# A change to a kernel

A Trainium2 kernel in raw Bass. Each change is traced through the code before it is run; then its result is given, and at the end why.

## The inputs

From the reference program:

~~~python
kernel_name = 'mk_adaln_d2_jaxref_r8_7abfa1'
~~~

The reference program's inputs, by name, type and shape:

~~~text
L0_attn_x: float32 [1, 1024, 256]
L0_attn_Wq: float32 [256, 256]
L0_attn_bq: float32 [256]
L0_attn_Wk: float32 [256, 256]
L0_attn_bk: float32 [256]
L0_attn_Wv: float32 [256, 256]
L0_attn_bv: float32 [256]
L0_attn_Wg: float32 [256, 256]
L0_attn_bg: float32 [256]
L0_attn_Wo: float32 [256, 256]
L0_attn_bo: float32 [256]
L0_ffn_gate_W_packed: int32 [2048, 128]
L0_ffn_gate_scales: float32 [2048, 8]
L0_ffn_up_W_packed: int32 [2048, 128]
L0_ffn_up_scales: float32 [2048, 8]
L0_ffn_down_W_packed: int32 [256, 1024]
L0_ffn_down_scales: float32 [256, 64]
L0_c: float32 [1, 256]
L0_wmod: float32 [256, 1536]
L1_attn_Wq: float32 [256, 256]
L1_attn_bq: float32 [256]
L1_attn_Wk: float32 [256, 256]
L1_attn_bk: float32 [256]
L1_attn_Wv: float32 [256, 256]
L1_attn_bv: float32 [256]
L1_attn_Wo: float32 [256, 256]
L1_attn_bo: float32 [256]
L1_ffn_ln1_w: float32 [256]
L1_ffn_ln2_w: float32 [256]
L1_ffn_Wq: float32 [256, 256]
L1_ffn_Wk: float32 [256, 256]
L1_ffn_Wv: float32 [256, 256]
L1_ffn_Wo: float32 [256, 256]
L1_ffn_A: float32 [256, 16]
L1_ffn_B: float32 [16, 1024]
L1_ffn_W_in_base: float32 [1024, 256]
L1_ffn_W_up_base: float32 [1024, 256]
L1_ffn_W_down: float32 [256, 1024]
L1_c: float32 [1, 256]
L1_wmod: float32 [256, 1536]
~~~

## The kernel

This version passes the check below. Parts that the changes do not touch are left out, as marked.

~~~python
from contextlib import ExitStack
import numpy as np
import concourse.bass as bass
from concourse import mybir
ALU = mybir.AluOpType
ACT = mybir.ActivationFunctionType
AX = mybir.AxisListType.X
F32 = mybir.dt.float32
F32R = mybir.dt.float32r
BF16 = mybir.dt.bfloat16
I32 = mybir.dt.int32
U16 = mybir.dt.uint16
P = 128
T = 1024
D = 256
H = 16
DH = D // H
NT = T // P
KC = D // P
# ... lines 20 to 29 left out
GROUPS = H // 4
BLOCKS = [(g, c) for c in range(NH) for g in range(GROUPS)]
def p1_banks():
    banks = []
    for blk, (g, c) in enumerate(BLOCKS):
        for ch in range(c + 1):
            for qt in range(4 * c, 4 * c + 4):
                w = min(HALF, (qt + 1) * P - ch * HALF)
                k = HALF // w
                for h0 in range(0, 4, k):
                    banks.append((blk, g, c, qt, ch, w, h0, k))
    return banks
BANKS = p1_banks()
# ... lines 43 to 54 left out
def attention_order():
# ... lines 56 to 60 left out
    maxima, outs = [], []
    loaded = [None] * len(BLOCKS)
# ... lines 63 to 66 left out
    def in_ring(what, i, cost):
# ... lines 68 to 70 left out
        order.append((what, i, b, holder[b]))
        holder[b] = (what, i)
        used += 1
        return b
    def ready_score():
        if scores == 2 * len(STEPS):
            return None
        i, half = divmod(scores, 2)
        blk = STEPS[i][0]
        if loaded[blk] is None:
            return None
        t = max(pair_free[half], loaded[blk])
# ... lines 83 to 90 left out
        blk, _, c, kt = STEPS[values]
        return max(ex[(values, 1)] + hop, copied if kt == 0 else 0.0)
    while values < len(STEPS) or maxima or outs:
        choice = []
        ring = freed[used % RING]
        if maxima:
            choice.append((max(maxima[0][0], ring), 0, "rowmax"))
        if outs:
            choice.append((max(outs[0][0], ring), 1, "out"))
        if banks < len(BANKS):
            choice.append((ring, 2, "max"))
        t = ready_value()
        if t is not None:
            choice.append((t, 4, "value"))
        t = ready_score()
        if t is not None:
            choice.append((t, 3, "score"))
        now = [x for x in choice if x[0] <= pe]
        t, _, what = min(now, key=lambda x: x[1]) if now else min(choice)
        pe = max(pe, t)
        if what == "max":
            blk, g, c, qt, ch, w, h0, k = BANKS[banks]
            b = in_ring("max", banks, k * (w / 2.4 + 14 + 58 * (ch == qt // 4)))
            dve = max(dve, pe + hop) + 157 + 1.04 * k * w
            freed[b] = dve + hop
            banks += 1
# ... lines 117 to 129 stand in the diff
            dve = max(dve, pe + hop) + 700
            freed[b] = dve + hop
        elif what == "score":
            i, half = divmod(scores, 2)
            blk, g, c, kt = STEPS[i]
            w = p2_cols(c, kt)[1]
            pe += 2 * (w / 2.4 + 14 + 58 * is_diag(c, kt))
            order.append(("score", i, half))
            act = max(act, pe + hop) + 160 + 1.7 * w
            ex[(i, half)] = act
            pair_free[half] = act + hop
            scores += 1
        else:
            blk, g, c, kt = STEPS[values]
            w = p2_cols(c, kt)[1]
            pe += 4 * w / 2.4 + 130
            order.append(("value", values))
            value_end.append(pe)
            values += 1
            if values == STEPS_END[blk]:
                order.append(("copy", blk))
                act = max(act, pe + hop) + 590
                copied = act + hop
# ... lines 153 to 158 stand in the diff
        def sb(name, shape, dt=F32):
            return ctx.enter_context(nc.sbuf_tensor(name, shape, dt))
        def sem(name):
            return ctx.enter_context(nc.semaphore(name))
        def overlay(*groups):
            made, most, size = [], 0, {F32: 4, F32R: 4, I32: 4, BF16: 2, U16: 2}
            for group in groups:
                with ExitStack() as e:
                    made.append([e.enter_context(nc.sbuf_tensor(*x)) for x in group])
                most = max(most, sum(int(np.prod(x[1][1:])) * size[x[2]] for x in group))
            sb("hold_" + groups[0][0][0], [P, most // 4], F32)
            return made
        x = sb("x", [P, NT, D])
        xn = sb("xn", [P, NT, D])
        y = xn[:, :, :].rearrange("p a b -> p (a b)").rearrange("p (c t) -> p c t", c=KC)
        rest = xn[:, :, :].rearrange("p a b -> p (a b)").rearrange("p (c t) -> p c t", c=4)
        att = xn
        hT = sb("hT", [P, KC, T])
        h_hi = sb("h_hi", [P, KC, T], F32R)
        h_lo = sb("h_lo", [P, KC, T], F32R)
        (w_hi, w_lo), (attT2,), (parts2,) = overlay(
# ... lines 180 to 184 left out
        (wmod0, raw0), (wmod1,), (scale,), (parts, vp), (b_hi, m_hi) = overlay(
# ... lines 186 to 188 left out
            [("parts", [P, 2, 3, T], BF16), ("vp", [P, NT, H, 32], F32)],
            [("b_hi", [P, F1], F32R), ("m_hi", [P, T], F32R)])
        raw = sb("raw", [P, 4, KC, D])
        ((wf_hi, wf_lo, gl, it, it_hi, it_lo, packed, wd, nib, sgn, dbl, r16), (v1, g, qT, km, _, _, cum), (_, nat),
         (qr, kr)) = overlay(
# ... lines 194 to 197 left out
            [("v1", [P, NT, 2, VW], F32), ("g", [P, NT, D], F32), ("qT", [P, KC, T], F32),
             ("km", [P, 2, 2, VW], F32), ("gap", [P, 7168 - 2 * NT * VW - NT * D - KC * T - 4 * VW], F32),
             ("packed_", [P, 3 * F0], I32), ("cum", [P, 4, 2, VW], F32)],
            [("gap2", [P, 7168], F32), ("nat", [P, 3 * F0], F32)],
            [("qr", [P, NH, H, HALF], BF16), ("kr", [P, NH, H, HALF], BF16)])
        nat3 = nat[:, :].rearrange("p (m x) -> p m x", m=3)
        (qk,), (pt,), (parts3,) = overlay([("qk", [P, NT, 2 * D], F32)], [("pt", [P, 4, 2, HALF], F32)],
# ... lines 205 to 207 left out
        def piece(l, n, half):
            if n < 2:
                return parts[:, n, :, half * HALF:(half + 1) * HALF]
            if half == 0:
                return early[:, n - 2, :, :]
            return late[:, n - 2, :, :] if l else parts2[:, n - 2, :, HALF:T]
# ... lines 214 to 220 left out
        rope_c = sb("rope_c", [P, 2, NT, DH])
        rope_s = sb("rope_s", [P, 2, NT, DH])
# ... lines 223 to 231 left out
        stats = sb("stats", [P, NT, 6])
        mv = sb("mv", [P, NT, 2])
        ve = sb("ve", [P, NT])
        sd = sb("sd", [P, NT])
        rs = sb("rs", [P, NT])
        ss = sb("ss", [P, NT])
# ... lines 238 to 258 left out
        bank = [psum[:, i, :] for i in range(8)]
        scr = nc.dram_tensor("parts_scratch", [4, 3, P, T], BF16, kind="Internal").ap()
        names = """ld_x ld_vec ld_wmod0 ld_wmod0b ld_raw0 ld_bias ld_rope ld_packed ld_wmod1
            ld_raw1 ld_raw2 ld_a ld_b
            idz bias_s bias_ok ident_ok spin_ok const_ok vp_ones kr_ones a_rep_ok b_zero
# ... lines 264 to 266 left out
            pj vj v_b g_b rp_t1 rp_t2 rp_add el_ex el_f sg
            q_t q_e kv kmd cu oc cd cr ca att_w
            att_t at_e wo_m ysem bt x_upd
            qt sp_h sp_r sp_m sp_l sp_p qr_ld0 qr_ld1 qr_ld2 qr_ld3 qr_ld4 qr_ld5 qr_ld6 qr_ld7 vp_e
# ... lines 271 to 273 left out
            dq w_sc wf_h wf_l g_m u_m gl_s it_s it_h it_l fdn out_done""".split()
        names += [f"{z}w{i}" for z in "qk" for i in range(4)]
        names += [f"nat{i}" for i in range(FC[1])] + [f"ld_scale{i}" for i in range(4)]
        S = {n: sem(n) for n in names}
        def low_part(l, w):
            return (S["sp_l"], 2 * l + w + 1) if w < 2 else (S["sp_p"], 6 * l + w - 1)
        def split_bank(l, w):
            return w if l == 0 else w % 4
        block = ctx.enter_context(nc.Block())
        @block.sync
        def _(sp):
            def load(dst, src, s):
                sp.dma_start(dst, src).then_inc(S[s], 16)
# ... lines 287 to 298 left out
            load(rope_c[:, :, :, :], a["rope_cos"].rearrange("p (l t d) -> p l t d", l=2, t=NT), "ld_rope")
            load(rope_s[:, :, :, :], a["rope_sin"].rearrange("p (l t d) -> p l t d", l=2, t=NT), "ld_rope")
# ... lines 301 to 329 left out
            def parts_out(l, half, dt):
                for is_k in range(2):
                    w2 = 2 * dt + is_k
                    tok = slice(half * HALF, (half + 1) * HALF)
                    sp.wait_ge(*low_part(l, 4 * half + w2))
                    sp.dma_start(scr[w2, :, :, tok].rearrange("s p t -> p s t"), piece(l, w2, half)).then_inc(S[f"{'qk'[is_k]}w{2 * half + dt}"], 16)
            def spread(l, half, g):
                tok = slice(half * HALF, (half + 1) * HALF)
                heads = slice(4 * (g % 2), 4 * (g % 2) + 4)
                for is_k, dst in enumerate((qr, kr)):
                    sp.wait_ge(S[f"{'qk'[is_k]}w{2 * half + g // 2}"], 16 * (l + 1))
                    for first, part, n in ((0, 0, 3), (3, is_k, 2), (5, 2 * is_k, 1)):
                        src = scr[2 * (g // 2) + is_k, part:part + n].rearrange("s (d h) t -> (s d) h t", d=DH)
                        sp.dma_start(dst[DH * first:DH * (first + n), half, 4 * g:4 * g + 4, :], src[:, heads, tok]
                                     ).then_inc(S[f"qr_ld{4 * half + g}"], 16)
            def row_max(l, blk):
                n = len(BLOCKS) * l + blk
                g, c = BLOCKS[blk]
                sp.wait_ge(S["m_c"], n + 1)
                sp.dma_start(qr[PARTS_ROWS:PARTS_ROWS + 3, c, 4 * g:4 * g + 4, :].rearrange("p h t -> p (h t)"),
                             m3T[0:48, n % 2, :]).then_inc(S[f"m_ld{n % 2}"], 16)
            for l in range(2):
                parts_out(l, 0, 0)
# ... lines 353 to 363 stand in the diff
                spread(l, 1, 1)
                spread(l, 1, 2)
                spread(l, 1, 3)
                for blk in range(3, len(BLOCKS)):
                    row_max(l, blk)
            sp.wait_ge(S["s2"], 2 * 2 * len(STEPS))
            sp.wait_ge(S["p1_s"], 2 * len(BANKS))
            for f in range(FC[1]):
                for m, n in enumerate(["W_in_base", "W_up_base", "W_down"]):
                    load(nat[:, m * F0 + f * D:m * F0 + (f + 1) * D],
                         a[f"L1_ffn_{n}"][f * P:(f + 1) * P, :], f"nat{f}")
            xout = out.rearrange("o (t p) d -> p (o t) d", p=P)
            for v in range(4):
                sp.wait_ge(S["x_upd"], 12 + v + 1)
                sp.dma_start(xout[:, 2 * v:2 * v + 2, :], x[:, 2 * v:2 * v + 2, :]).then_inc(S["out_done"], 16)
            sp.wait_ge(S["out_done"], 64)
        @block.tensor
        def _(pe):
            def mm3(dst, st_hi, st_lo, mv_hi, mv_lo, first, last):
                pe.matmul(dst, st_hi, mv_hi, start=first, stop=False)
                pe.matmul(dst, st_hi, mv_lo, start=False, stop=False)
                return pe.matmul(dst, st_lo, mv_hi, start=False, stop=last)
            def layer_norm(n):
                for u in range(4):
                    half, dt = divmod(u, 2)
# ... lines 389 to 396 left out
            def token_major(t, dst, c0, c1, b0=None):
                for kc in range(KC):
                    m = mm3(dst, h_hi[:, kc, t * P:(t + 1) * P], h_lo[:, kc, t * P:(t + 1) * P],
                            w_hi[:, kc, c0:c1], w_lo[:, kc, c0:c1], kc == 0, kc == KC - 1 and b0 is None)
                if b0 is not None:
                    if b0 == 0 and t == 0:
                        pe.wait_ge(S["spin_ok"], 1)
                        pe.wait_ge(S["bias_ok"], 48)
                    m = pe.matmul(dst, spin[0:3, 0:P], bias[:, b0:b0 + c1 - c0], start=False, stop=True)
                return m
            def attention_transposes(k):
                for u in range(4):
                    half, dt = divmod(u, 2)
# ... lines 410 to 414 left out
            def out_projection(k):
                for u in range(4):
                    half, dt = divmod(u, 2)
# ... lines 418 to 433 left out
            def mlp_in(f, n):
                i, half = divmod(n, 2)
# ... lines 436 to 459 left out
            def mlp_down(f, n):
                i, half = divmod(n, 2)
# ... lines 462 to 492 left out
            for t in range(NT):
# ... lines 494 to 499 left out
                token_major(t, bank[4 + 2 * (t % 2)][:, :], 0, 512, 0).then_inc(S["pj"], 1)
                if t == 0:
                    pe.wait_ge(S["wt_lo"], 4)
                token_major(t, bank[5 + 2 * (t % 2)][:, :], 512, 1024, 512).then_inc(S["vj"], 1)
# ... lines 504 to 509 left out
            def q_transpose(t):
# ... lines 511 to 513 left out
                elif t == 0:
# ... lines 515 to 518 left out
            def kv_pair(t):
# ... lines 520 to 522 left out
                elif t > 1:
# ... lines 524 to 550 left out
            for t in range(NT):
# ... lines 552 to 558 left out
                if t + 1 < NT:
# ... lines 560 to 581 left out
            def project(t):
                pe.wait_ge(S["ln_hl"], 8 + 2 * (t // 4) + 2)
                if t >= 2:
                    pe.wait_ge(S["rp_t2"], 8 + t - 1)
                    pe.wait_ge(S["vp_e"], t - 1)
                token_major(t, bank[4 + 2 * (t % 2)][:, :], 0, 512, 4 * D).then_inc(S["pj"], 1)
                token_major(t, bank[5 + 2 * (t % 2)][:, 0:D], 512, 768).then_inc(S["vj"], 1)
            def spread_transposes(half):
                pe.wait_ge(S["rp_add"], 8 + 4 * half + 4)
                if half:
                    pe.wait_ge(S["vp_e"], 8)
                for w in range(4 * half, 4 * half + 4):
                    dt, is_k = (w // 2) % 2, w % 2
                    for j in range(4):
                        c0 = is_k * D + dt * P
                        m = pe.transpose(bank[split_bank(0, w)][:, j * P:(j + 1) * P], qk[:, 4 * half + j, c0:c0 + P], ident[:, :])
                    m.then_inc(S["qt"], 1)
            for t in range(5):
                project(t)
            spread_transposes(0)
            for t in range(5, 8):
                project(t)
            pe.wait_ge(S["ln_f"], 12)
            idle(8, 0)
# ... lines 606 to 612 stand in the diff
                        return
                    what, i = before
                    if what == "max":
                        pe.wait_ge(S["p1_mx"], len(BANKS) * l + i + 1)
                    elif what == "rowmax":
                        pe.wait_ge(S["m_c"], len(BLOCKS) * l + i + 1)
                    else:
                        pe.wait_ge(S["att_w"], 8 * (l + 1) + i + 1)
                if l == 0:
                    idle(4, 3)
                loaded = []
                for what, i, *at in ORDER:
                    if what == "max":
                        blk, g, c, qt, ch, w, h0, k = BANKS[i]
                        if blk not in loaded:
                            loaded.append(blk)
                            pe.wait_ge(S[f"qr_ld{4 * c + g}"], 16 * 6 * (l + 1))
                        bank_free(at[1])
                        diag = ch == qt // 4
                        for j in range(k):
                            h = 4 * g + h0 + j
                            b = bank[at[0]][:, j * w:(j + 1) * w]
                            m = pe.matmul(b, qr[0:PARTS_ROWS, c, h, (qt - 4 * c) * P:(qt - 4 * c + 1) * P],
                                          kr[0:PARTS_ROWS, ch, h, 0:w], start=True, stop=not diag)
# ... lines 637 to 642 stand in the diff
                        bank_free(at[1])
                        pe.transpose(bank[at[0]][:, :].bitcast(BF16)[0:48, 0:P],
                                     m3[:, n % 2, :, :, :].rearrange("p a b c -> p (a b c)"), identb[:, :]
                                     ).then_inc(S["m_t"], 1)
                    elif what == "score":
                        blk, gp, c, kt = STEPS[i]
                        n = 2 * (len(STEPS) * l + i) + at[0]
                        q0, w = p2_cols(c, kt)
                        if kt == 0 and at[0] == 0:
                            if blk == 0:
                                pe.wait_ge(S["kr_ones"], 4)
                                pe.wait_ge(S["sp_r"], 8 * l + 8)
                            nb = len(BLOCKS) * l + blk
                            pe.wait_ge(S[f"m_ld{nb % 2}"], 16 * (nb // 2 + 1))
                        if i >= 1:
                            pe.wait_ge(S["ex"], n - 1)
                        for j in range(2):
                            h = 4 * gp + 2 * at[0] + j
                            m = pe.matmul(bank[4 + 2 * at[0] + j][:, 0:w], kr[0:PARTS_ROWS + 3, kt // 4, h, (kt % 4) * P:(kt % 4 + 1) * P],
                                          qr[0:PARTS_ROWS + 3, c, h, q0 - c * HALF:HALF], start=True, stop=not is_diag(c, kt))
                            if is_diag(c, kt):
                                m = pe.matmul(bank[4 + 2 * at[0] + j][:, 0:P], tri[:, :], identb[:, :],
                                              start=False, stop=True)
                        m.then_inc(S["s2"], 1)
                    elif what == "value":
                        blk, gp, c, kt = STEPS[i]
# ... lines 669 to 674 stand in the diff
                            m = pe.matmul(bank[3][32 * j:32 * j + 32, q0 - c * HALF:q0 - c * HALF + w],
                                          vp[:, kt, 4 * gp + j, :], pt[:, (n + j // 2) % 4, j % 2, 0:w],
                                          start=kt == 0, stop=kt == 4 * c + 3)
                        m.then_inc(S["pv"], 2)
                    elif what == "out":
                        n = 8 * l + i
                        pe.wait_ge(S["ob"], n + 1)
                        bank_free(at[1])
                        for j in range(4):
                            m = pe.transpose(bank[at[0]][:, j * P:(j + 1) * P], osb[:, n % 2, j * P:(j + 1) * P], ident[:, :])
                        m.then_inc(S["ot"], 1)
                pe.wait_ge(S["p1_mx"], len(BANKS) * (l + 1))
            attention(0)
            attention_transposes(1)
            out_projection(1)
            update(2)
            pe.wait_ge(S["ld_raw2"], 64)
            pe.wait_ge(S["a_rep_ok"], 2)
            for kc in range(KC):
                for o in range(KC):
                    m = pe.matmul(bank[1][:, kc * 96:(kc + 1) * 96], raw[:, 3, o, kc * P:(kc + 1) * P],
# ... lines 696 to 705 left out
                    for dt in range(KC):
                        m = pe.transpose(bank[4 + v][:, j * D + dt * P:j * D + (dt + 1) * P],
                                         hT[:, dt, (2 * v + j) * P:(2 * v + j + 1) * P], ident[:, :])
                m.then_inc(S["u_t"], 1)
            pe.wait_ge(S["ln_f"], 16)
            idle(12, 0)
            for half in range(2):
                pe.wait_ge(S["dg"], 4 * half + 4)
                pe.matmul(bank[4 + half][:, :], ones[:, :], t1[:, half, :], start=True, stop=True
                          ).then_inc(S["rb_m"], 1)
            idle(12, 3)
            for w in range(8):
                half, dt, is_k = w // 4, (w // 2) % 2, w % 2
                pe.wait_ge(S["ln_hl"], 12 + 2 * half + 2)
                if w >= 4:
                    pe.wait_ge(S["sp_r"], 8 + w - 3)
                tok = slice(half * HALF, (half + 1) * HALF)
                for kc in range(KC):
                    c0 = is_k * D + dt * P
                    m = mm3(bank[w % 4][:, :], w_hi[:, kc, c0:c0 + P], w_lo[:, kc, c0:c0 + P],
# ... lines 726 to 735 stand in the diff
            pe.wait_ge(S["ab"], 2)
            for half in range(2):
                pe.wait_ge(S["h_ok"], 2 * half + 2)
                tok = slice(half * HALF, (half + 1) * HALF)
                for kc in range(KC):
                    m = mm3(bank[half][0:96, :], a_hi[:, kc, :], a_lo[:, kc, :], h_hi[:, kc, tok], h_lo[:, kc, tok],
                            kc == 0, kc == KC - 1)
                m.then_inc(S["ha_m"], 1)
            for half in range(2):
                pe.wait_ge(S["at_e"], 8 + 2 * half + 2)
                for kc in range(KC):
                    m = pe.matmul(bank[2 + half][0:96, :], woa[:, kc, :],
                                  attT[2][:, kc, half * HALF:(half + 1) * HALF], start=kc == 0, stop=kc == KC - 1)
                m.then_inc(S["z_m"], 1)
            pe.wait_ge(S["bst"], 2)
            mlp(1)
            update(3)
        @block.scalar
        def _(act):
            def weight_hi(i, dst, off):
                if i == 0:
                    act.wait_ge(S["ld_raw0"], 80)
                elif i == 5:
                    act.wait_ge(S["ld_raw1"], 64)
                    act.wait_ge(S["vj"], 8)
                elif i == 9:
# ... lines 762 to 764 left out
                src = raw0[:, i] if i < 5 else raw[:, (i - 5) % 4]
                act.copy(dst[:, :, off:off + D], src).then_inc(S["wt_hi"], 1)
# ... lines 767 to 769 left out
            def layer_norm_mod(n):
                l, second = divmod(n, 2)
                act.wait_ge(S["mod_ok"], (1, 2, 3, 3)[n])
                for u in range(4):
                    half, dt = divmod(u, 2)
                    act.wait_ge(S["ln_t"], 4 * n + u + 1)
                    act.activation(hT[:, dt, half * HALF:(half + 1) * HALF], bank[u][:, :], ACT.Identity,
                                   scale=onep[:, l, 6 * second + 2 + dt:6 * second + 3 + dt],
                                   bias=mod[:, l, 6 * second + dt:6 * second + dt + 1]).then_inc(S["ln_f"], 1)
            def attention_out(k):
                for u in range(4):
                    half, dt = divmod(u, 2)
                    act.wait_ge(S["att_t"], 4 * k + u + 1)
                    b, dst = bank[(6, 7, 0, 1)[u]], attT[k][:, dt, half * HALF:(half + 1) * HALF]
                    if k == 1:
                        q = act.activation(dst, b[:, :], ACT.Identity, bias=vec[:, 3, dt:dt + 1])
                    else:
                        q = act.copy(dst, b[:, :])
                    q.then_inc(S["at_e"], 1)
            def projected(k):
                act.wait_ge(S["mod_ok"], k + 2)
                for u in range(4):
                    half, dt = divmod(u, 2)
# ... lines 793 to 829 stand in the diff
                        n = 2 * (len(STEPS) * l + i) + at[0]
                        w = p2_cols(c, kt)[1]
                        if l == 1 and i == 1 and at[0] == 0:
                            act.wait_ge(S["qw3"], 32)
                            act.wait_ge(S["kw3"], 32)
                        act.wait_ge(S["s2"], n + 1)
                        if n >= 4:
                            act.wait_ge(S["pv"], n - 3)
                        b = 4 + 2 * at[0]
                        act.activation(pt[:, n % 4, :, 0:w], psum[:, b:b + 2, 0:w], ACT.Exp, scale=0.25
                                       ).then_inc(S["ex"], 1)
                        if l == 0 and at[0] == 0 and i in (20, 24, 28):
                            weight_hi(9 + (i - 20) // 4, w_hi, (i - 20) // 4 * D)
                        if l == 1 and at[0] == 1 and i - SPARE in (1, 3, 5, 7):
                            mlp_operand_hi((i - SPARE) // 2)
                    elif what == "rowmax":
                        n = len(BLOCKS) * l + i
                        act.wait_ge(S["m_t"], n + 1)
                        if n >= 2:
# ... lines 849 to 854 stand in the diff
                        if n >= 2:
                            act.wait_ge(S["ot"], n - 1)
                        act.copy(osb[:, n % 2, :], bank[3][:, :]).then_inc(S["ob"], 1)
            def mlp_weights_hi(f, i):
                n = FC_BASE[f] + i
                if n >= 2:
                    act.wait_ge(S["fdn"], 2 * (n - 1))
                if f == 0:
                    act.wait_ge(S["w_sc"], i + 1)
                    src = wd[:, i % 2, :].rearrange("p (m k) -> p m k", k=D)
                else:
                    act.wait_ge(S[f"nat{i}"], 48)
                    src = nat3[:, :, i * D:(i + 1) * D]
                act.copy(wf_hi[:, i % 2, :].rearrange("p (m k) -> p m k", k=D), src).then_inc(S["wf_h"], 2)
            def mlp(f, func):
                units = 2 * FC[f]
                for n in range(units + 1):
                    N = 2 * FC_BASE[f] + n
                    if n < units:
                        act.wait_ge(S["g_m"], N + 1)
# ... lines 875 to 880 left out
                        act.copy(it_hi[:, N % 2, :], it[:, N % 2, :]).then_inc(S["it_h"], 1)
# ... lines 882 to 884 left out
            act.copy(vec[:, :, :], bank[4][:, 0:7 * KC].rearrange("p (i c) -> p i c", c=KC)).then_inc(S["vec_ok"], 1)
# ... lines 886 to 892 left out
            for s in range(NT + 1):
                if s < NT:
                    vg = bank[5 + 2 * (s % 2)]
                    act.wait_ge(S["vj"], s + 1)
                    act.copy(v1[:, s, :, 0:P], vg[:, 0:D].rearrange("p (f k) -> p f k", f=2)).then_inc(S["v_b"], 1)
                    act.copy(g[:, s, :], vg[:, D:2 * D]).then_inc(S["g_b"], 1)
                if s >= 1:
                    act.wait_ge(S["rp_add"], s)
                    act.activation(t2[:, (s - 1) % 2, :], qk[:, s - 1, :], ACT.Exp, bias=minus1[:, :]).then_inc(S["el_ex"], 1)
            act.wait_ge(S["g_b"], 8)
            act.activation(g[:, :, :], g[:, :, :], ACT.Sigmoid).then_inc(S["sg"], 1)
            for t in range(NT):
                if 2 <= t < 6:
                    weight_hi(t + 3, (w_hi, w_hi, w_hi, woT[1])[t - 2], (0, D, 2 * D, 0)[t - 2])
                act.wait_ge(S["q_t"], t + 1)
                act.copy(qT[:, :, t * P:(t + 1) * P], bank[t % 2][:, 0:D].rearrange("p (c k) -> p c k", c=KC)
                         ).then_inc(S["q_e"], 1)
            attention_out(0)
            projected(0)
            mlp_weights_hi(0, 0)
            layer_norm_std(1)
            layer_norm_mod(1)
            mlp(0, ACT.Gelu_apprx_tanh)
            for u in range(4):
                half, dt = divmod(u, 2)
                act.wait_ge(S["fdn"], 2 * FC[0] - 1 + half)
                act.activation(y[:, dt, half * HALF:(half + 1) * HALF], bank[u][:, :], ACT.Identity,
# ... lines 920 to 929 stand in the diff
            act.wait_ge(S["woa_m"], 1)
            act.copy(woa[:, :, :], bank[1][:, 0:192].rearrange("p (c k) -> p c k", c=KC)).then_inc(S["woa_ok"], 1)
            layer_norm_std(3)
            layer_norm_mod(3)
            for t in range(NT):
                act.wait_ge(S["u_t"], t // 2 + 1)
                if t >= 2:
                    act.wait_ge(S["ss_ok"], t - 1)
                act.activation(t2[:, t % 2, 0:D], bank[4 + t // 2][:, (t % 2) * D:(t % 2 + 1) * D], ACT.Square,
                               accum_out=ss[:, t:t + 1]).then_inc(S["ss_ok"], 1)
            act.wait_ge(S["ss_ve"], 1)
            act.activation(sd[:, :], ve[:, :], ACT.Sqrt).then_inc(S["ss_sd"], 1)
            for half in range(2):
                act.wait_ge(S["rb_m"], half + 1)
                act.copy(rb[:, half * HALF:(half + 1) * HALF], bank[4 + half][:, :]).then_inc(S["rb_ok"], 1)
            for u in range(4):
# ... lines 946 to 953 stand in the diff
            for half in range(2):
                act.wait_ge(S["z_m"], half + 1)
                act.activation(t1[0:96, half, :], bank[2 + half][0:96, :], ACT.Tanh).then_inc(S["z_ok"], 1)
            mlp(1, ACT.Silu)
            for u in range(4):
                half, dt = divmod(u, 2)
                act.wait_ge(S["fs"], u + 1)
                act.activation(y[:, dt, half * HALF:(half + 1) * HALF], hT[:, dt, half * HALF:(half + 1) * HALF],
                               ACT.Identity, scale=gate[:, 1, 10 + dt:11 + dt]).then_inc(S["ysem"], 1)
        @block.vector
        def _(ve_):
            dve = ve_
            def weight_lo(i, off):
                dve.wait_ge(S["wt_hi"], i + 1)
                src = raw0[:, i] if i < 5 else raw[:, (i - 5) % 4]
                dve.tensor_tensor(w_lo[:, :, off:off + D], src, w_hi[:, :, off:off + D].bitcast(F32),
                                  ALU.subtract).then_inc(S["wt_lo"], 1)
            def layer_norm_stats(n, t0):
                for t in range(t0, t0 + 2):
                    if n == 0:
# ... lines 974 to 977 left out
                for t in range(max(t0 - 2, 0), NT if t0 == NT - 2 else t0):
                    dve.wait_ge(S["ln_stats"], 8 * n + t + 1)
                    dve.bn_aggr(mv[:, t, :], stats[:, t, :]).then_inc(S["ln_mv"], 1)
            def layer_norm(n):
# ... lines 982 to 986 left out
                for t in range(NT):
                    dst, src = xn[:, t, :], x[:, t, :]
                    if n == 1:
                        dst, src = dst.rearrange("p (c j) -> p j c", c=KC), src.rearrange("p (j c) -> p j c", c=KC)
                    dve.tensor_scalar(dst, src, mv[:, t, 0:1], rs[:, t:t + 1],
                                      ALU.subtract, ALU.mult).then_inc(S["ln_xn"], 1)
            def halves(n, first=0, last=4):
                for u in range(first, last + 1):
                    if u < last:
                        half, dt = divmod(u, 2)
# ... lines 997 to 999 left out
                    if u > first:
                        half, dt = divmod(u - 1, 2)
# ... lines 1002 to 1031 left out
            def pairs(ap, l, i):
                if l == 0:
                    return ap.rearrange("p (h j two) -> p h j two", h=2 * H, two=2)[:, :, :, i]
                return ap.rearrange("p (g two j h) -> p g two j h", g=4, two=2, h=8)[:, :, i, :, :]
            def rope_cos(l, t):
# ... lines 1037 to 1039 left out
                if l == 0:
                    z = [v.rearrange("p (h d) -> p h d", d=DH) for v in (t1[:, t % 2, :], bank[4 + 2 * (t % 2)][:, :])]
                    c = rope_c[:, l, t, :].unsqueeze(1).to_broadcast([P, 2 * H, DH])
                else:
                    z = [v.rearrange("p (g d h) -> p g d h", g=4, h=8) for v in (t1[:, t % 2, :], bank[4 + 2 * (t % 2)][:, :])]
                    c = rope_c[:, l, t, :].unsqueeze(1).unsqueeze(3).to_broadcast([P, 4, DH, 8])
                dve.tensor_tensor(z[0], z[1], c, ALU.mult).then_inc(S["rp_t1"], 1)
            def rope_sin(l, t):
                if l == 0 and t >= 2:
                    dve.wait_ge(S["el_f"], t - 1)
                for i in range(2):
                    z = pairs(t2[:, t % 2, :], l, i), pairs(bank[4 + 2 * (t % 2)][:, :], l, 1 - i)
                    s = rope_s[:, l, t, :].rearrange("p (j two) -> p two j" if l == 0 else "p (two j) -> p two j", two=2)[:, i, :]
                    if l == 0:
                        s = s.unsqueeze(1).to_broadcast([P, 2 * H, DH // 2])
                    else:
                        s = s.unsqueeze(1).unsqueeze(3).to_broadcast([P, 4, DH // 2, 8])
# ... lines 1057 to 1073 left out
            def split(l, first=0, last=8):
                for w in range(first, last + 1):
                    if w < last:
                        half, n = divmod(w, 4)
                        dve.wait_ge(S["sp_h"], 8 * l + w + 1)
                        if w >= 4:
                            dve.wait_ge(*low_part(l, w - 4))
                        dve.tensor_tensor(rest[:, w % 4, :], bank[split_bank(l, w)][:, :],
                                          piece(l, n, half)[:, (0, 2)[n % 2], :], ALU.subtract
                                          ).then_inc(S["sp_r"], 1)
                    if first < w <= 2:
                        half, n = divmod(w - 1, 4)
                        dve.wait_ge(S["sp_m"], 8 * l + w)
                        dve.tensor_tensor(piece(l, n, half)[:, (2, 0)[n % 2], :], rest[:, (w - 1) % 4, :],
                                          piece(l, n, half)[:, 1, :], ALU.subtract).then_inc(S["sp_l"], 1)
            def scaled_product(u, w, f_sem, ok_sem, ok_base):
                half, dt = divmod(u, 2)
# ... lines 1091 to 1096 left out
            def scaled_low(u, hi_sem, ok_sem):
                half, dt = divmod(u, 2)
# ... lines 1099 to 1102 left out
            def low_rank_halves():
# ... lines 1104 to 1109 left out
                for i in range(4):
                    dve.wait_ge(S[f"qw{i}"], 32)
                    dve.wait_ge(S[f"kw{i}"], 32)
# ... lines 1113 to 1116 left out
            def mlp_operands(k):
                if k == 0:
                    dve.wait_ge(S["vj"], 24)
                    low_rank_halves()
                elif k <= 8 and k % 2 == 1:
                    scaled_product(k // 2, 6, "h_f", "h_ok", 0)
                elif k <= 8:
                    scaled_low(k // 2 - 1, "h_hi_s", "h_ok")
            def attention(l):
                for what, i, *at in ORDER:
                    if what == "max":
                        n = len(BANKS) * l + i
                        blk, g, c, qt, ch, w, h0, k = BANKS[i]
# ... lines 1130 to 1133 left out
                        dst = mx[:, nb % 2, h0:h0 + k, qt - 4, ch] if c else m16[:, nb % 2, h0:h0 + k, qt]
                        dve.tensor_reduce(dst, bank[at[0]][:, 0:k * w].rearrange("p (k w) -> p k w", k=k), AX, ALU.max
                                          ).then_inc(S["p1_mx"], 1)
                        if l == 0 and i == BANKS_END[0] - 1:
                            split(0, 4, 8)
# ... lines 1139 to 1142 left out
                    elif what == "score" and l == 0 and at[0] == 0 and i in (22, 26, 30):
                        weight_lo(9 + (i - 22) // 4, (i - 22) // 4 * D)
                    elif what == "score" and l == 1 and at[0] == 0 and i >= SPARE:
                        mlp_operands(i - SPARE)
                    elif what == "out":
# ... lines 1148 to 1153 left out
                        dve.reciprocal(rd[:, :, :], b[:, :, :, DH]).then_inc(S["at_r"], 1)
                        dve.wait_ge(S["at_r"], n + 1)
                        dve.tensor_tensor(att[:, 4 * c:4 * c + 4, 4 * gp * DH:4 * (gp + 1) * DH].rearrange(
                            "p t (h d) -> p t h d", h=4), b[:, :, :, 0:DH],
                            rd[:, :, :].unsqueeze(3).to_broadcast([P, 4, 4, DH]), ALU.mult).then_inc(S["att_w"], 1)
            def dequantise_bits(i):
                j, odd = divmod(i, 2)
# ... lines 1161 to 1188 left out
            def mlp_weights_lo(f, i):
# ... lines 1190 to 1192 left out
                src = wd[:, i % 2, :].rearrange("p (m k) -> p m k", k=D) if f == 0 else nat3[:, :, i * D:(i + 1) * D]
                dve.wait_ge(S["wf_h"], 2 * n + 2)
                dve.tensor_tensor(wf_lo[:, i % 2, :].rearrange("p (m k) -> p m k", k=D), src,
# ... lines 1196 to 1211 left out
            for t0 in range(0, NT, 2):
# ... lines 1213 to 1227 left out
            for s in range(NT + 2):
                if s < NT:
                    rope_cos(0, s)
                if 1 <= s <= NT:
# ... lines 1232 to 1234 left out
                if s < NT:
                    rope_sin(0, s)
                elif s == NT:
# ... lines 1238 to 1249 left out
            def normalise(t):
                dve.wait_ge(S["cr"], t + 1)
                b = bank[4 + t % 2][:, 0:2 * VW].rearrange("p (f e) -> p f e", f=2)
                dve.tensor_tensor(att[:, t, :].rearrange("p (f h d) -> p f h d", f=2, h=8),
                                  b[:, :, 0:P].rearrange("p f (h d) -> p f h d", h=8),
                                  rc[:, 1, :, :].unsqueeze(3).to_broadcast([P, 2, 8, DH]), ALU.mult
# ... lines 1256 to 1299 left out
            for s in range(NT + 1):
                if s < NT:
# ... lines 1302 to 1304 left out
                if s < NT:
                    rope_sin(1, s)
                if s == 4:
                    split(0, 0, 4)
# ... lines 1309 to 1316 left out
            for t in range(NT):
# ... lines 1318 to 1324 left out
            split(1)
# ... lines 1326 to 1339 left out
            for u in range(4):
                half, dt = divmod(u, 2)
# ... lines 1342 to 1346 left out
        def _(pool):
# ... lines 1348 to 1357 left out
            blocks = bd[:, 0:P].rearrange("p (h d) -> p h d", d=DH)
            pool.affine_select(out=blocks, in_=blocks, compare_op=ALU.is_ge, fill=0.0, base=0,
                               pattern=[[-DH, 8], [0, DH]], channel_multiplier=1).then_inc(S["idz"], 1)
            pool.affine_select(out=bd[:, P:VW], in_=bd[:, P:VW], compare_op=ALU.is_ge, fill=0.0, base=0,
                               pattern=[[-DH, 8]], channel_multiplier=1).then_inc(S["idz"], 1)
# ... lines 1363 to 1365 left out
            pool.affine_select(out=blocks, in_=blocks, compare_op=ALU.is_ge, fill=0.0, base=DH - 1,
                               pattern=[[DH, 8], [0, DH]], channel_multiplier=-1)
            pool.affine_select(out=bd[:, P:VW], in_=bd[:, P:VW], compare_op=ALU.is_ge, fill=0.0, base=DH - 1,
                               pattern=[[DH, 8]], channel_multiplier=-1).then_inc(S["const_ok"], 1)
# ... lines 1370 to 1386 left out
            for t in range(NT):
# ... lines 1388 to 1396 left out
            def mlp(f):
# ... lines 1398 to 1410 left out
                if f == 0:
# ... lines 1412 to 1416 left out
                    pool.memset(vp[:, :, :, :], 1.0).then_inc(S["vp_ones"], 1)
# ... lines 1418 to 1429 left out
            def low_parts(l, first, last):
                for w in range(first, last):
                    half, n = divmod(w, 4)
                    pool.wait_ge(S["sp_m"], 8 * l + w + 1)
                    pool.tensor_tensor(piece(l, n, half)[:, (2, 0)[n % 2], :], rest[:, w % 4, :],
                                       piece(l, n, half)[:, 1, :], ALU.subtract).then_inc(S["sp_p"], 1)
            def attention(l):
                for blk, (g, c) in enumerate(BLOCKS):
# ... lines 1438 to 1441 left out
                    if c:
                        pool.wait_ge(S["m_max"], len(FULL) * l + FULL.index(blk) + 1)
# ... lines 1444 to 1461 left out
def rope_tables():
    f = np.float32
    cos, sin = np.zeros((2, T, DH), f), np.zeros((2, T, DH), f)
    inv = (f(1.0) / np.power(f(10000.0), np.arange(0, DH, 2, dtype=f) / f(DH))).astype(f)
# ... lines 1466 to 1468 left out
    theta = np.power(f(10000.0), f(-2.0) * np.arange(DH // 2, dtype=f) / f(DH)).astype(f)
# ... lines 1470 to 1472 left out
    return [np.ascontiguousarray(x.reshape(2, NT, P, DH).transpose(2, 0, 1, 3).reshape(P, 2 * NT * DH)) for x in (cos, sin)]
# ... lines 1474 to 1481 left out
def kernel(**inputs):
# ... lines 1483 to 1500 left out
    spread = _np.arange(D).reshape(2, 8, DH).transpose(0, 2, 1).reshape(-1)
# ... lines 1502 to 1513 left out
~~~

## The check

Each version is built for the chip and then run in the instruction-level simulator with its race detector on. The run must end, and the outputs must be finite and agree with the reference within bounds. A version can fail by a data race, a semaphore race, a deadlock, NaN or inf, wrong values, a read of memory that it has not written, or a refusal by the build. The simulator fills memory that was never written with NaN and refuses most reads of bytes that still belong to an earlier tile.

## Change 1, to the kernel above

~~~diff
--- before.py
+++ after.py
@@ -117,13 +117,13 @@
             if banks == BANKS_END[blk]:
                 if c == 1:
                     dve += 250
-                maxima.append((dve + 1700, blk))
+                maxima.append((dve + (1700 if blk else 200), blk))
         elif what == "rowmax":
             blk = maxima.pop(0)[1]
             b = in_ring("rowmax", blk, 80)
             act = max(act, pe + hop) + 255
             freed[b] = act + hop
-            loaded[blk] = act + 3300
+            loaded[blk] = act + (3300 if blk else 4400)
         elif what == "out":
             blk = outs.pop(0)[1]
             b = in_ring("out", blk, 520)
@@ -153,6 +153,7 @@
                 outs.append((copied, blk))
     return order
 ORDER = attention_order()
+V_BEHIND = (1, 3, 5, 7, 9, 14, 17, 20)
 def build(nc, a, out):
     ctx = ExitStack()
     with ctx:
@@ -353,11 +354,15 @@
                 spread(l, 0, 0)
                 spread(l, 0, 1)
                 parts_out(l, 0, 1)
+                if l == 1:
+                    parts_out(1, 1, 0)
+                    parts_out(1, 1, 1)
                 spread(l, 0, 2)
                 row_max(l, 0)
                 spread(l, 0, 3)
-                parts_out(l, 1, 0)
-                parts_out(l, 1, 1)
+                if l == 0:
+                    parts_out(0, 1, 0)
+                    parts_out(0, 1, 1)
                 row_max(l, 1)
                 spread(l, 1, 0)
                 row_max(l, 2)
@@ -606,7 +611,8 @@
             spread_transposes(1)
             def attention(l):
                 pe.wait_ge(S["sp_r"], 8 * l + (8 if l else 4))
-                pe.wait_ge(S["vp_e"], 8 * l + 8)
+                if l == 0:
+                    pe.wait_ge(S["vp_e"], 8)
                 pe.wait_ge(S["const_ok"], 1)
                 def bank_free(before):
                     if before is None:
@@ -637,6 +643,11 @@
                             if diag:
                                 m = pe.matmul(b[:, w - P:w], identb[:, :], tri[:, :], start=False, stop=True)
                         m.then_inc(S["p1_s"], 1)
+                        if i in V_BEHIND and l == 1:
+                            t = V_BEHIND.index(i)
+                            if t:
+                                pe.wait_ge(S["vp_e"], 8 * l + t)
+                            token_major(t, bank[3][:, 0:D], 512, 768).then_inc(S["vj"], 1)
                     elif what == "rowmax":
                         n = len(BLOCKS) * l + i
                         pe.wait_ge(S["m_step"], 4 * n + 4)
@@ -669,6 +680,8 @@
                         n = 2 * (len(STEPS) * l + i)
                         q0, w = p2_cols(c, kt)
                         pe.wait_ge(S["ex"], n + 2)
+                        if i == 0:
+                            pe.wait_ge(S["vp_e"], 8 * l + 8)
                         if kt == 0 and 8 * l + blk:
                             pe.wait_ge(S["ob"], 8 * l + blk)
                         for j in range(4):
@@ -726,10 +739,6 @@
                             h_hi[:, kc, tok], h_lo[:, kc, tok], kc == 0, kc == KC - 1)
                 m.then_inc(S["qt"], 1)
             pe.wait_ge(S["rb_ok"], 2)
-            for t in range(NT):
-                if t >= 2:
-                    pe.wait_ge(S["vp_e"], 8 + t - 1)
-                token_major(t, bank[5 + 2 * (t % 2)][:, 0:D], 512, 768).then_inc(S["vj"], 1)
             attention(1)
             attention_transposes(2)
             pe.wait_ge(S["at_e"], 12)
@@ -793,37 +802,41 @@
                     act.wait_ge(S["wo_m"], 4 * k + u + 1)
                     act.activation(y[:, dt, half * HALF:(half + 1) * HALF], bank[2 + u][:, :], ACT.Identity,
                                    scale=gate[:, k, 4 + dt:5 + dt], bias=gbo[:, k, dt:dt + 1]).then_inc(S["ysem"], 1)
-            def v_copy(l, first=0, last=NT):
-                for t in range(first, last):
-                    act.wait_ge(S["vj"], 8 * (l + 1) + t + 1)
-                    if l == 0 and t == 0:
-                        act.wait_ge(S["vp_ones"], 1)
-                    act.copy(vp[:, t, :, 0:DH], bank[5 + 2 * (t % 2)][:, 0:D].rearrange("p (h d) -> p h d", h=H)
-                             ).then_inc(S["vp_e"], 1)
-            def split(l, first=0, last=8):
-                def middle(w):
-                    act.wait_ge(S["sp_r"], 8 * l + w + 1)
-                    half, n = divmod(w, 4)
-                    act.copy(piece(l, n, half)[:, 1, :], rest[:, w % 4, :]
-                             ).then_inc(S["sp_m"], 1)
-                for w in range(first, last + 1):
+            def v_copy(l, t, src):
+                act.wait_ge(S["vj"], 8 * (l + 1) + t + 1)
+                if l == 0 and t == 0:
+                    act.wait_ge(S["vp_ones"], 1)
+                act.copy(vp[:, t, :, 0:DH], src[:, 0:D].rearrange("p (h d) -> p h d", h=H)
+                         ).then_inc(S["vp_e"], 1)
+            def split_hi(l, w):
+                half, n = divmod(w, 4)
+                act.wait_ge(S["qt"], 8 * l + w + 1)
+                if l == 1 and w == 0:
+                    for i in range(4):
+                        act.wait_ge(S[f"qw{i}"], 16)
+                        act.wait_ge(S[f"kw{i}"], 16)
+                act.copy(piece(l, n, half)[:, (0, 2)[n % 2], :], bank[split_bank(l, w)][:, :]
+                         ).then_inc(S["sp_h"], 1)
+            def split_middle(l, w):
+                act.wait_ge(S["sp_r"], 8 * l + w + 1)
+                half, n = divmod(w, 4)
+                act.copy(piece(l, n, half)[:, 1, :], rest[:, w % 4, :]
+                         ).then_inc(S["sp_m"], 1)
+            def split(l, last):
+                for w in range(last + 1):
                     if w < last:
-                        half, n = divmod(w, 4)
-                        act.wait_ge(S["qt"], 8 * l + w + 1)
-                        if l == 1 and w == 0:
-                            for i in range(4):
-                                act.wait_ge(S[f"qw{i}"], 16)
-                                act.wait_ge(S[f"kw{i}"], 16)
-                        act.copy(piece(l, n, half)[:, (0, 2)[n % 2], :], bank[split_bank(l, w)][:, :]
-                                 ).then_inc(S["sp_h"], 1)
-                    if w > first:
-                        middle(w - 1)
+                        split_hi(l, w)
+                    if w:
+                        split_middle(l, w - 1)
             def mlp_operand_hi(u):
                 half, dt = divmod(u, 2)
                 act.wait_ge(S["h_f"], u + 1)
                 act.copy(h_hi[:, dt, half * HALF:(half + 1) * HALF], t2[:, u % 2, :]).then_inc(S["h_hi_s"], 1)
             def attention(l):
                 act.activation(sd[:, 0:1], minus1[:, :], ACT.Exp)
+                if l == 0:
+                    split_middle(0, 4)
+                    split_middle(0, 5)
                 for what, i, *at in ORDER:
                     if what == "score":
                         blk, gp, c, kt = STEPS[i]
@@ -849,6 +862,11 @@
                             act.wait_ge(S[f"m_ld{n % 2}"], 16 * (n // 2))
                         act.copy(m3T[0:48, n % 2, :], bank[at[0]][:, :].bitcast(BF16)[0:48, 0:P]
                                  ).then_inc(S["m_c"], 1)
+                        if n == 0:
+                            split_middle(0, 6)
+                            split_middle(0, 7)
+                    elif what == "max" and i in V_BEHIND and l == 1:
+                        v_copy(l, V_BEHIND.index(i), bank[3])
                     elif what == "copy":
                         n = 8 * l + i
                         act.wait_ge(S["pv"], 2 * (len(STEPS) * l + STEPS_END[i]))
@@ -920,10 +938,13 @@
                                scale=gate16[:, dt:dt + 1]).then_inc(S["ysem"], 1)
             layer_norm_std(2)
             layer_norm_mod(2)
-            v_copy(0, 0, 5)
-            split(0, 0, 4)
-            v_copy(0, 5, 8)
-            split(0, 4, 8)
+            for t in range(5):
+                v_copy(0, t, bank[5 + 2 * (t % 2)])
+            split(0, 4)
+            for t in range(5, 8):
+                v_copy(0, t, bank[5 + 2 * (t % 2)])
+            for w in range(4, 8):
+                split_hi(0, w)
             attention(0)
             attention_out(1)
             projected(1)
@@ -946,8 +967,7 @@
                 half, dt = divmod(u, 2)
                 act.wait_ge(S["a_f"], u + 1)
                 act.copy(h_hi[:, dt, half * HALF:(half + 1) * HALF], t2[:, u % 2, :]).then_inc(S["a_hi_s"], 1)
-            split(1)
-            v_copy(1)
+            split(1, 8)
             attention(1)
             attention_out(2)
             mlp_weights_hi(1, 0)
~~~

### Trace

1. The hunks, in order.
 - Planner: block 0's row maximum is ready at `dve + 200`, and its load takes 4400. This changes `ORDER` for PE, ACT and DVE.
 - `V_BEHIND`: eight indices into `BANKS`.
 - Sync: in layer 1, `parts_out(1, 1, *)` moves ahead of `spread(l, 0, 2)` and `row_max(l, 0)`. Layer 0 keeps its order.
 - PE, `attention`: the top wait on `vp_e` remains for layer 0 only. Layer-1 V projections go to `bank[3][:, 0:D]` behind chosen maxima, and value 0 waits `vp_e` 8l+8.
 - PE main: the layer-1 V loop in banks 5 and 7 is removed.
 - ACT: `v_copy` takes a source, and `split` is divided into `split_hi` and `split_middle`. Middles 4 and 5 run at the start of attention(0), 6 and 7 after row maximum 0, and the layer-1 V copies run at `max` entries.

2. Bank counts. `HALF` is 512. For c=0, a block has widths 128, 256, 384, 512 with k = 4, 2, 1, 1, giving 1+2+4+4 = 11 banks. Block 0 is banks 0..10 and block 1 is 11..21. So V_BEHIND puts tokens 0..4 in block 0 (1, 3, 5, 7, 9) and 5..7 in block 1 (14, 17, 20). All eight tokens are named once, in rising order.

3. Can value 0 precede max 20 in `ORDER`? Then PE would wait `vp_e` 16 for projections it has not issued. Let T be the modelled DVE end of bank 10. Costs are 157 + 1.04·k·w: about 690 for 512 columns, 556 for 384. Running ends for banks 11..17 are about T+690, 1380, 2070, 2626, 3182, 3738, 4294. The layout of banks 0..3 and the later value bank 3 suggest a ring of three, although its constant is left out. Bank 20 then issues near T+4300 plus hop, or a bank later through the row maximum's slot. Block 0 is loaded no earlier than T+200+255+4400, or T+4855. Value 0 also needs both score halves and two Exp costs of 160+1.7·512, about 1030 each: beyond T+6900. At a tie, `max` has priority 2 against value 4. Max 20 precedes value 0 by roughly 2 µs.

4. PE and ACT on bank 3 in layer 1. Token 0: PE is past `sp_r` 16, and DVE's `sp_r` itself follows `sp_h`, so both readers of w=7 in bank 3 (`split_bank(1, 7)` = 3) are finished. Token 1 at max 3 waits `vp_e` 9, which comes from ACT's copy at its max-1 entry, after `vj` 17. Token 7 at max 20 waits 15; its copy waits `vj` 24 and raises `vp_e` to 16. Value 0 waits 16 before it writes bank 3. Writes and reads alternate strictly, so no PE/ACT conflict is left in the bank.

5. Could ACT block between copies? The row-0 maximum lies among them in `ORDER`, and ACT waits there for `m_t`. PE reaches that transpose in the same order, after `m_step`, which depends on DVE's block-0 maxima. Those depend on no later V copy. Both queues follow one list, so no cycle forms here.

6. Accumulation flags. `token_major` with `b0=None` starts at kc=0 and stops at kc=1, six matmuls in a row into 256 fp32 columns, half a bank. The first flag clears the bank's written bits as the Trainium skill states for PSUM, and the values later start with `start=kt == 0` in their own quadrants. The preceding `m.then_inc(S["p1_s"], 1)` is issued before `m` is reassigned.

7. Operands that now live longer: `h_hi`, `h_lo`, `w_hi`, `w_lo` are read until `vj` 24. `mlp_operands(0)` waits `vj` 24 on DVE before `scaled_low` overwrites `h_lo`; ACT's `mlp_operand_hi`, which overwrites `h_hi`, waits `h_f`, which follows. `weight_hi(9...)` is guarded by `l == 0`. `parts2` overlays `w_hi`, but `piece(1, ...)` uses `late`. `attT2` is written only after attention(1). No printed write reaches these bytes early.

8. The removed PE waits: the loop's `vp_e` waits guarded banks 5 and 7, which it no longer writes. `rb_ok` 2 still stands and protects banks 4 and 5 before the scores. Banks 6 and 7 were last read by the Square activations, which precede the norm chain that leads to `rb_ok`.

9. `vp` overwritten in layer 1: ACT's copy follows `vj` 17, a PE matmul later than every layer-0 value. PE matmuls complete in program order according to the Trainium skill, so those reads are over.

10. ACT in layer 0. `split_hi` 4..7 waits `qt` 5..8 and raises `sp_h` to 8 without waiting for DVE. The hi writes go to different pieces and the sources are banks 4..7, so running them together collides with nothing. DVE enters `split(0, 4, 8)` after max 10, waiting `sp_h` 5..8, `sp_l` 1, 2 and `sp_p` 1, 2. ACT's middles 4 and 5 then get `sp_r` 5 and 6. The maxima before that need only `qr_ld0`, from half 0. The middles still run 4, 5, 6, 7, so every `sp_m` count keeps its meaning.

11. Middles 6 and 7 after row maximum 0: does Pool need them before it makes `m_step` 4? `low_parts` waits `sp_m` up to 8. If the second half ran before Pool's block 0, Pool would wait on ACT, ACT on `m_t`, PE on `m_step`: a cycle. The call sites of `low_parts` are left out (lines 1438 to 1461). The printed lines do not show that cycle. Sync agrees with a late second half: `row_max(l, 0)` stands before `parts_out(0, 1, 0)`, and DVE splits half 1 only after the block-0 maxima.

12. `rest` is `xn`, the storage of `att`. DVE's first `out` follows `ob`, an ACT copy placed after the score entries, hence after row maximum 0 and middles 6 and 7. ACT's reads of `rest` are ordered ahead. Score 0 in PE still waits `sp_r` 8 before writing banks 4..7. Pool's reads rest on left-out waits.

13. Sync in layer 1: `parts_out(1, 1, *)` needs `sp_p` up to 12. ACT finishes `split(1, 8)` before attention(1), and blocks 0 and 1 already have their spreads issued, so Pool can progress even if its half-1 lows follow block 0. The scratch writes are half-1 tokens, while the pending layer-1 spreads read half 0. Layer-0 half-1 reads finished through `qr_ld4..7`, on which PE waited. ACT's `qw3`/`kw3` 32 wait at score 1 is now met sooner.

14. Weighing: the riskiest new access is the V projection into bank 3, closed by `pe.wait_ge(S["vp_e"], 8 * l + t)` and by value 0's wait for 16, with max 20 planned well ahead. The remaining doubt is Pool's unseen order in step 11, a deadlock if its second half of lows came first. Nothing printed establishes a fault, so the forecast is that the version passes.

Verdict before the run: it passes the check (chance of passing: 79 in 100).

### Result

The version passed the check.

## Why change 1 passed

A near version deadlocked:

~~~text
DeadlockException: Deadlock detected!
simulate(): machine quiescent with 12 timeline(s) still parked — deadlock:
  Core 0: ACT waits for PE, PE waits for ACT.
  Core 0: ACT is stuck at I-5782 (EventSemaphore, just before kernel.py:863): m_t (Sem189) is 9 and must be >= 10. PE I-3375 (Matmult, kernel.py:655) would add 1, but comes 6 instructions after I-3368, where PE is stuck; 6 more instructions would add to it.
  Core 0: PE is stuck at I-3368 (EventSemaphore, just before kernel.py:688): vp_e (Sem184) is 15 and must be >= 16. ACT I-5785 (TensorCopy, kernel.py:809) would add 1, but comes 2 instructions after I-5782, where ACT is stuck.
[cut]
~~~

From that version to this one:

~~~diff
--- before.py
+++ after.py
@@ -118,5 +118,5 @@
                 if c == 1:
                     dve += 250
-                maxima.append((dve + (1700 if blk else 600), blk))
+                maxima.append((dve + (1700 if blk else 200), blk))
         elif what == "rowmax":
             blk = maxima.pop(0)[1]
@@ -124,5 +124,5 @@
             act = max(act, pe + hop) + 255
             freed[b] = act + hop
-            loaded[blk] = act + 3300
+            loaded[blk] = act + (3300 if blk else 4400)
         elif what == "out":
             blk = outs.pop(0)[1]
@@ -154,5 +154,5 @@
     return order
 ORDER = attention_order()
-V_BEHIND = (2, 5, 8, 14, 17, 20, 23, 26)
+V_BEHIND = (1, 3, 5, 7, 9, 14, 17, 20)
 def build(nc, a, out):
     ctx = ExitStack()
~~~

The easiest place to break was the layer-1 hand-over of `bank[3]`. V projections now ride behind chosen `max` entries, and value 0 then waits `vp_e` 16 (`8 * l + 8`). PE and ACT each follow `ORDER` in sequence, so all eight projections and copies must be listed before value 0. What keeps this right is `V_BEHIND = (1, 3, 5, 7, 9, 14, 17, 20)`. This rule comes from the code.

The near version's last entry was 26. Its message has PE at `vp_e` 15 needing 16. Token waits reach at most 8 + 7 = 15, so this is value 0's wait. ACT is held at `m_t` 10, which is row maximum n = 9, block 1 of layer 1. The missing `vp_e` copy comes after it. PE's transpose for that `m_t` comes after value 0. That list therefore had value 0, then row maximum 1, then max 26: a cycle.

The count of 15 also shows token 6, at max 23, copied before the stop. Max 20 thus already preceded value 0 in that list, so the new indices alone likely suffice (not run). The planner edits move block 0's earliest load from T+4155 to T+4855 (600+255+3300 against 200+255+4400), which adds margin.

On a chip. No chip run of this version is shown, and a pass in the simulator leaves that open.

The trace in hindsight. Step 3 decided it: it asked whether value 0 could come before max 20, which is the near version's failure with max 26. Its sums recount: 157 + 1.04·512 is about 690, 384 columns give 556, bank 17 ends near T+4294, and T+4855 plus two Exps of about 1030 passes T+6900. Step 3 rested on the unprinted `RING` and step 11 on the left-out `low_parts` calls; steps 7 and 12 also leaned on left-out code. The pass settles that Pool's order closes no cycle under the simulator, and that the moved middles and `parts_out` calls do not race there.

To carry over. When work is hung on entries of a schedule that two in-order engines both follow, check that every producer entry and its copy precede, in that list, the first entry that waits for the full count. Recheck this whenever the planner's costs or the chosen indices change.
